# A change to a kernel

A Trainium2 kernel in raw Bass. Each change is traced through the code before it is run; then its result is given, and at the end why.

## The inputs

The reference program's inputs, by name, type and shape:

~~~text
L0_attn_x: float32 [8, 512, 256]
L0_attn_w_gate: float32 [256, 4]
L0_attn_w_q: float32 [256, 128]
L0_attn_w_k: float32 [4, 256, 128]
L0_attn_w_v: float32 [4, 256, 256]
L0_attn_w_gk1: float32 [4, 256, 16]
L0_attn_w_gk2: float32 [4, 16, 128]
L0_attn_b_gk: float32 [4, 128]
L0_attn_w_ks: float32 [256, 128]
L0_attn_w_vs: float32 [256, 256]
L0_attn_w_gk1s: float32 [256, 16]
L0_attn_w_gk2s: float32 [16, 128]
L0_attn_b_gks: float32 [128]
L0_attn_w_g: float32 [256, 256]
L0_attn_w_o: float32 [256, 256]
L0_attn_norm_w: float32 [64]
L0_ffn_Ws: float32 [256, 8]
L0_ffn_bs: float32 [8]
L0_ffn_W1: float32 [8, 256, 1024]
L0_ffn_b1: float32 [8, 1024]
L0_ffn_W2: float32 [8, 1024, 256]
L0_ffn_b2: float32 [8, 256]
~~~

## The kernel

This version passes the check below. Parts that the changes do not touch are left out, as marked.

~~~python
from contextlib import ExitStack
from itertools import product
import concourse.bass as bass
from concourse import mybir
F32 = mybir.dt.float32
BF16 = mybir.dt.bfloat16
F16 = mybir.dt.float16
I32 = mybir.dt.int32
ALU = mybir.AluOpType
ACT = mybir.ActivationFunctionType
AX = mybir.AxisListType
P = 128
B, S, D = 8, 512, 256
NT = B * S // P
TB = S // P
NH, HDK, HDV = 4, 32, 64
M, CAP = 4, 256
# ... lines 18 to 20 left out
CH = 64
NCH = S // CH
NSH = B
NG = NSH + B * M * CAP // S
# ... lines 25 to 48 left out
def half(c, h):
    at = c if h < 2 else 1 - c
    return slice(CH * at, CH * at + CH)
def routed(g):
    return FIRST <= g < NG - 1
def step_of(s, first):
    b, odd = divmod(s - first, 2)
    return b if not odd and 0 <= b < B else None
def build(nc, x, w_gate, w_q, w_k, w_v, w_gk1, w_gk2, b_gk, w_ks, w_vs, w_gk1s, w_gk2s, b_gks, w_g, w_o,
# ... lines 58 to 64 left out
    with ExitStack() as ctx:
# ... lines 66 to 73 left out
        bank = [attn[:, i, :] for i in range(4)] + [t[:, :] for t in flat]
# ... lines 75 to 77 left out
        after = sb("after", [P, P])
# ... lines 79 to 135 left out
        wq = dv("wq", [P, 2, P])
# ... lines 137 to 145 left out
        eq = dv("eq", [P, S])
        ek = dv("ek", [P, S])
        fe = dv("fe", [P, 2, NCH])
        qd = dv("qd", [P, S])
        kd = dv("kd", [P, S])
        kt = dv("kt", [P, TB, P])
        vv = dv("vv", [P, 2, TB, D])
        am = dv("am", [P, NH, TB, CH])
        vst = dv("vst", [P, NCH, HDV])
        tst = dv("tst", [P, NCH, HDV])
# ... lines 156 to 200 left out
        one_hot = lambda lo, n: gs[:, :, :].rearrange("p t d -> p (t d)")[:, lo:lo + E * n * NT // 2].bitcast(F16).rearrange(
# ... lines 202 to 208 left out
        w_room = [at[:, 4096 * h:4096 * h + 4096] for at in (xT_flat, gs_flat) for h in range(2)]
# ... lines 210 to 234 left out
        d_z = sem("d_z"); d_k = sem("d_k"); d_q = sem("d_q"); d_v = sem("d_v")
        d_y = sem("d_y"); d_soft = sem("d_soft"); d_g = sem("d_g")
        d_scan = sem("d_scan"); d_lo = sem("d_lo"); d_dec = sem("d_dec")
        d_f = sem("d_f"); d_ek = sem("d_ek"); d_eq = sem("d_eq"); d_kd = sem("d_kd"); d_qd = sem("d_qd")
        d_kp = sem("d_kp"); d_kt = sem("d_kt"); d_s = sem("d_s"); d_am = sem("d_am"); d_vs = sem("d_vs")
        d_u = sem("d_u"); d_chain = sem("d_chain"); d_t = sem("d_t"); d_o = sem("d_o"); d_ob = sem("d_ob")
# ... lines 241 to 245 left out
        f_on = sem("f_on"); f_on2 = sem("f_on2"); f_tp = sem("f_tp"); f_ont = sem("f_ont")
        f_y = sem("f_y"); f_x1 = sem("f_x1"); out_st = sems("out_st", 2)
        f_st = sem("f_st"); f_mv = sem("f_mv"); f_lnv = sem("f_lnv"); f_rstd = sem("f_rstd")
        f_shift = sem("f_shift"); f_xn2 = sem("f_xn2"); xp_st = sem("xp_st"); f_tp2 = sem("f_tp2"); f_xt2 = sem("f_xt2")
        f_l = sem("f_l"); f_l8 = sem("f_l8")
# ... lines 251 to 266 left out
        def _(pool):
# ... lines 268 to 272 left out
            def select(ap, pattern, base, mult, op=ALU.is_ge, fill=0.0):
                step(nc.gpsimd.affine_select(out=ap, in_=ap, compare_op=op, fill=fill, base=base,
                                             pattern=pattern, channel_multiplier=mult))
# ... lines 276 to 294 left out
            for c in range(2):
                select(causal[CH * c:CH * c + CH, :], [[1, CH]], 0, -1)
            rstd_a(3)
            step(nc.gpsimd.memset(rmask[:, :], 1.0))
            step(nc.gpsimd.memset(rmask[:, :].rearrange("p (c t) -> p c t", c=NCH)[:, :, CH // 2:CH // 2 + 1], 0.0))
            for h in range(2):
                step(nc.gpsimd.iota(ibuf[:, (B // 2) * h:(B // 2) * h + (B // 2), :, :],
                                    pattern=[[0, (B // 2)], [0, TB], [CAP, M]],
                                    base=CAP - 1, channel_multiplier=0))
# ... lines 304 to 312 left out
            for m in range(M):
                step(nc.gpsimd.memset(keyw[:, m:m + 1], float(M - m)))
            step(nc.gpsimd.memset(am[:, :, :, :], 0.0))
# ... lines 316 to 321 left out
            moves = list(product(range(TB), range(2)))
            def scatter(b, lo, hi):
                for j, k in moves[lo:hi]:
                    t = b * TB + j
                    nc.gpsimd.indirect_dma_start(
                        x_c[b], bass.IndirectOffsetOnAxis(sidx[:, k, t:t + 1], 0), xn[:, t, :], None,
                        bounds_check=MROWS - 1, oob_is_err=False).then_inc(scat[b % 2], 16)
            def gather_back(b, lo, hi):
                for j, k in moves[lo:hi]:
                    t = b * TB + j
                    nc.gpsimd.indirect_dma_start(
                        og[:, b % 2, k, j, :], None, o_m[b],
                        bass.IndirectOffsetOnAxis(gidx[:, k, t:t + 1], 0),
                        bounds_check=MROWS - 1, oob_is_err=False).then_inc(f_g[b % 2], 16)
            pool.wait_ge(r_idx, 4)
            pool.wait_ge(zero_st, 16 * B)
# ... lines 338 to 349 stand in the diff
                pool.wait_ge(d_st[(last - 1) % 2], 16 * ((last - 1) // 2 + 1))
# ... lines 351 to 364 stand in the diff
            for b in range(LAST):
                scatter_slot(b, b + 3)
            pool.wait_ge(scat[0], 16 * 2 * TB * (B // 2))
            pool.wait_ge(scat[1], 16 * 2 * TB * (B // 2 - 1))
            gather_slot(0, 10)
# ... lines 370 to 388 left out
            for e in range(E):
# ... lines 390 to 393 left out
                for j in range(JT):
                    pool.wait_ge(e_ye, JT * e + j + 1)
                    nc.gpsimd.indirect_dma_start(
                        outf, bass.IndirectOffsetOnAxis(idxs[:, e, j:j + 1], 0), ye[:, e % 2, j, :], None,
                        bounds_check=B * S - 1, oob_is_err=True, compute_op=ALU.add).then_inc(e_st, 16)
            pool.wait_ge(e_st, 16 * JT * E)
        @block.sync
        def _(sp):
# ... lines 402 to 417 left out
            def clear_rooms(lo, hi):
                for b in range(lo, hi):
# ... lines 420 to 428 left out
            sp.dma_start(wq[:, :, :], kp(w_q)).then_inc(w_in, 16)
# ... lines 430 to 433 left out
            for h in range(2):
                sp.dma_start(nwc[HDV * h:HDV * h + HDV, :], norm_w.rearrange("(n a) -> n a", a=1)).then_inc(w_in2, 16)
# ... lines 436 to 450 left out
            def store_group(g):
                if g == NG - 1:
                    return
                sp.wait_ge(d_ob, g + 1)
                n = g - FIRST
                rows = o_m[n // 2][S * (n % 2):S * (n % 2) + S, :] if routed(g) else o_s[S * g:S * g + S, :]
# ... lines 457 to 474 left out
            def store_out(b):
                sp.wait_ge(f_x1, 2 * b + 2)
# ... lines 477 to 482 left out
            for s in range(NG):
                if routed(s + 3):
                    load_group(s + 3)
                if step_of(s, 15) is not None:
                    store_out(step_of(s, 15))
                if step_of(s, 12) is not None:
                    load_xr(step_of(s, 12))
                if s >= 1:
                    store_group(s - 1)
                if step_of(s, 10) is not None:
                    load_osh(step_of(s, 10))
                if step_of(s, 15) is not None:
                    store_xp(step_of(s, 15))
# ... lines 496 to 509 left out
            sp.wait_ge(d_v, 2 * NG)
# ... lines 511 to 523 left out
        def _(act):
# ... lines 525 to 570 left out
            def values(g, h):
                act.wait_ge(d_v, 2 * g + h + 1)
                if g >= 2:
                    act.wait_ge(d_o, g - 1)
                nc.scalar.activation(vv[:, g % 2, 2 * h:2 * h + 2, :],
                                     bank[7].rearrange("p (j d) -> p j d", j=2), ACT.Copy).then_inc(d_vs, 1)
# ... lines 577 to 585 left out
            def group_out(g):
                act.wait_ge(d_o, g + 1)
                if g >= 2:
                    act.wait_ge(d_st[g % 2], 16 * (g // 2))
                rows = ob[:, g % 2, :, :].rearrange("p j (h v) -> p h j v", h=NH)
                heads = attn[:, :, 0:TB * HDV].rearrange("p h (j v) -> p h j v", j=TB)
                nc.scalar.activation(rows[:, 0:2, :, :], heads[:, 0:2, :, :], ACT.Copy)
                for c in range(2):
                    ins = nc.scalar.activation(rows[CH * c:CH * c + CH, 2:4, :, :],
                                               heads[half(c, 2), 2:4, :, :], ACT.Copy)
                ins.then_inc(d_ob, 1)
            def keys_in(g):
                act.wait_ge(d_kp, g + 1)
                if g >= 1:
                    act.wait_ge(d_u, g)
                nc.scalar.activation(kt[:, :, :].rearrange("p j c -> p (j c)"), bank[5], ACT.Copy).then_inc(d_kt, 1)
            def decays(g):
                lo, hi = slice(0, CH // 2), slice(CH // 2, CH)
# ... lines 604 to 606 left out
                    act.wait_ge(d_t, g - 1)
                nc.scalar.activation(fe[:, g % 2, 0:NCH - 1].unsqueeze(2),
                                     chunks(cum[:, :])[:, 1:NCH, CH // 2 - 1:CH // 2], ACT.Exp, scale=1.0 / GN)\
                    .then_inc(d_f, 1)
                if g >= 1:
# ... lines 612 to 618 stand in the diff
                ins.then_inc(d_eq, 1)
            def squares(b):
                act.wait_ge(f_oa, b + 1)
                nc.scalar.activation(osq, oa, ACT.Square).then_inc(f_sq, 1)
            def head_rstd(b):
                act.wait_ge(f_hs, b + 1)
                nc.scalar.activation(hl[:, :], hs[:, :], ACT.Ln, bias=epst[:, 0:1], scale=1.0 / HDV)\
# ... lines 626 to 641 left out
            def out_t(b, at=(0, 1)):
                for k in range(2):
                    act.wait_ge(f_tp, 2 * b + k + 1)
                    nc.scalar.activation(ont[:, k, :], bank[at[k]], ACT.Copy).then_inc(f_ont, 1)
            def norm_t(b):
                for k in range(2):
                    act.wait_ge(f_tp2, 2 * b + k + 1)
                    nc.scalar.activation(xn2t[:, k, :], bank[2 + k], ACT.Copy).then_inc(f_xt2, 1)
# ... lines 650 to 655 left out
            def group_out_last():
                rows = ob[:, (NG - 1) % 2, :, :].rearrange("p j (h v) -> p h j v", h=NH)
                heads = attn[:, :, 0:TB * HDV].rearrange("p h (j v) -> p h j v", j=TB)
                act.wait_ge(d_o, NG)
                act.wait_ge(d_st[(NG - 1) % 2], 16 * ((NG - 1) // 2))
                for q in range(2):
                    j = slice(2 * q, 2 * q + 2)
                    nc.scalar.activation(rows[:, 0:2, j, :], heads[:, 0:2, j, :], ACT.Copy)
                    for c in range(2):
                        ins = nc.scalar.activation(rows[CH * c:CH * c + CH, 2:4, j, :],
                                                   heads[half(c, 2), 2:4, j, :], ACT.Copy)
                    ins.then_inc(d_ob, 1)
# ... lines 668 to 670 left out
            def head_rstd_half(h):
                at = slice(2 * NH * h, 2 * NH * h + 2 * NH)
                act.wait_ge(f_hs, LAST + h + 1)
                nc.scalar.activation(hl[:, at], hs[:, at], ACT.Ln, bias=epst[:, 0:1], scale=1.0 / HDV)\
                    .then_inc(f_hl, 1)
                act.wait_ge(f_hl, LAST + h + 1)
                nc.scalar.activation(hr[:, at], hl[:, at], ACT.Exp, scale=-0.5).then_inc(f_hr, 1)
            def row_rstd_half(h):
                at = slice(2 * h, 2 * h + 2)
                act.wait_ge(f_mv, LAST * TB + 2 * h + 2)
                nc.scalar.activation(lnv[:, at], mv[:, at, 1], ACT.Ln, bias=epst[:, 0:1]).then_inc(f_lnv, 1)
                act.wait_ge(f_lnv, LAST + h + 1)
                nc.scalar.activation(rstd[:, at], lnv[:, at], ACT.Exp, scale=-0.5).then_inc(f_rstd, 1)
# ... lines 684 to 688 left out
            def out_t_half(h):
                act.wait_ge(f_tp, 2 * LAST + h + 1)
                nc.scalar.activation(half_cols(ont, h), by_k(bank[h]), ACT.Copy).then_inc(f_ont, 1)
            def norm_t_half(h):
                act.wait_ge(f_tp2, 2 * LAST + h + 1)
# ... lines 694 to 702 stand in the diff
                    group_out(s - 1)
                if route is not None:
                    norm2(route)
                if head is not None:
                    squares(head)
                if turn is not None:
                    out_t(turn)
                if route is not None:
                    norm_t(route)
                if s < NG:
                    keys_in(s)
                    values(s, 1)
                if routed(s + 2):
                    rows_in(s + 2, 0)
                if s + 1 < NG:
# ... lines 718 to 723 stand in the diff
                    row_rstd(stats)
            group_out_last()
            out_t(LAST - 1, (4, 7))
            row_rstd(LAST - 2)
            norm2(LAST - 2)
# ... lines 729 to 748 left out
            def rows_t(e, r):
                for k in range(2):
                    act.wait_ge(e_tp, 2 * e + k + 1)
                    nc.scalar.activation(xet[:, r, k, :], bank[k][:, :], ACT.Copy).then_inc(e_xt, 1)
            def e_slot(e, r, first, last, col):
                if not first:
                    act.wait_ge(e_y, JT * (e - 1))
                for f in range(FT):
# ... lines 757 to 759 left out
                    if f == 3 and not last:
                        rows_t(e + 1, 1 - r)
            rows_t(0, 0)
            for e in range(E):
                e_slot(e, e % 2, e < 2, e == E - 1, lambda f: slice(e * FT + f, e * FT + f + 1))
        @block.vector
        def _(dve):
            def stats_a(b):
# ... lines 768 to 775 left out
                nc.vector.tensor_scalar(vare[:, b % 2, :], mva[:, b % 2, :, 1], EPS, None, ALU.add).then_inc(a_var, 1)
            def norm_a(b):
                dve.wait_ge(a_rstd, b + 1)
                for j in range(TB):
                    nc.vector.tensor_scalar(xn[:, b * TB + j, :], xa[:, b % 4, j, :], mva[:, b % 2, j, 0:1],
                                            rstda[:, b % 2, j:j + 1], ALU.subtract, ALU.mult).then_inc(a_xn, 1)
# ... lines 782 to 806 left out
            def probabilities():
                dve.wait_ge(r_exp, 1)
                step(nc.vector.tensor_reduce(rs[1][:, :], rt[1][:, :, :], AX.X, ALU.add))
                step(nc.vector.reciprocal(rs[2][:, :], rs[1][:, :]))
                step(nc.vector.tensor_tensor(rt[2][:, :, :], rt[1][:, :, :], per_m(rs[2][:, :]), ALU.mult))
            def top(k):
# ... lines 813 to 816 left out
                step(nc.vector.tensor_tensor(rt[6][:, :, :], rt[3][:, :, :], keyb, ALU.mult))
                step(nc.vector.tensor_reduce(rs[5][:, :], rt[6][:, :, :], AX.X, ALU.max))
                step(nc.vector.tensor_tensor(pick[k][:, :, :], rt[6][:, :, :], per_m(rs[5][:, :]), ALU.is_equal))
                if k == 0:
                    step(nc.vector.scalar_tensor_tensor(rt[7][:, :, :], pick[0][:, :, :], -4.0, prob[:, :, :],
                                                        ALU.mult, ALU.add))
                else:
                    nc.vector.tensor_tensor(rt[8][:, :, :], pick[0][:, :, :], pick[1][:, :, :], ALU.add)\
                        .then_inc(r_rout, 1)
                    step(nc.vector.tensor_tensor(rs[6][:, :], value[0][:, :], value[1][:, :], ALU.add))
                    step(nc.vector.reciprocal(rs[7][:, :], rs[6][:, :]))
            def room():
                dve.wait_ge(r_suf, 1)
                suf = bank[4][:, 0:NT * M].rearrange("p (t m) -> p t m", m=M)
                step(nc.vector.tensor_scalar(rt[0][:, :, :], suf, float(CAP - 1), None, ALU.is_le))
# ... lines 832 to 834 left out
            def assign(k):
                step(nc.vector.tensor_tensor(rt[2][:, :, :], pick[k][:, :, :], rt[0][:, :, :], ALU.mult))
                step(nc.vector.tensor_reduce(rs[8][:, :], rt[2][:, :, :], AX.X, ALU.add))
                step(nc.vector.tensor_tensor(rt[3][:, :, :], rt[2][:, :, :], rt[1][:, :, :], ALU.mult))
                step(nc.vector.tensor_reduce(rs[9][:, :], rt[3][:, :, :], AX.X, ALU.add))
                step(nc.vector.tensor_tensor(rs[10][:, :], value[k][:, :], rs[7][:, :], ALU.mult))
                step(nc.vector.tensor_tensor(wt[:, k, :], rs[10][:, :], rs[8][:, :], ALU.mult))
                nc.vector.tensor_copy(gidx[:, k, :], rs[9][:, :]).then_inc(r_idx, 1)
                step(nc.vector.tensor_scalar(rs[10][:, :], rs[8][:, :], -OUT_OF_RANGE, OUT_OF_RANGE,
                                             ALU.mult, ALU.add))
                step(nc.vector.tensor_tensor(rs[11][:, :], rs[10][:, :], rs[9][:, :], ALU.add))
# ... lines 846 to 853 left out
            def gate_in(g):
                dve.wait_ge(d_z, g + 1)
                z = bank[4]
                if not routed(g):
                    ins = nc.vector.tensor_scalar(ybuf[:, :], z, bcol[:, SHARED:SHARED + 1], None, ALU.add)
                else:
                    m = pieces(g)[0][0]
                    ins = nc.vector.tensor_tensor(ybuf[:, :].rearrange("p (m t) -> p m t", m=2),
                                                  z.rearrange("p (m t) -> p m t", m=2),
# ... lines 863 to 869 stand in the diff
                    am[:, :, :, :],
                    causal[:, :].bitcast(I32).unsqueeze(1).unsqueeze(1).to_broadcast([P, NH, TB, CH]),
                    attn[:, :, 0:TB * CH].rearrange("p h (j t) -> p h j t", j=TB)).then_inc(d_am, 1)
            def gate_log(g):
                dve.wait_ge(d_soft, 3 * g + 3)
                nc.vector.scalar_tensor_tensor(ybuf[:, :], ybuf[:, :], 0.0, zln[:, :], ALU.min, ALU.subtract)\
                    .then_inc(d_g, 1)
            def states(g):
                dve.wait_ge(d_u, g + 1)
                dve.wait_ge(d_f, g + 1)
                heads = [lo // CH for _, lo, _ in pieces(g)]
                for c in range(NCH - 1):
                    u = bank[5 + c % 2][:, CH * (c // 2):CH * (c // 2) + CH]
# ... lines 883 to 886 left out
                    else:
                        chained(nc.vector.scalar_tensor_tensor(vst[:, c, :], vst[:, c - 1, :],
                                                               fe[:, g % 2, c - 1:c], u, ALU.mult, ALU.add))
                if g >= 1:
                    dve.wait_ge(d_o, g)
                nc.vector.tensor_tensor(tst[:, 1:NCH, :], vst[:, 0:NCH - 1, :],
                                        fe[:, g % 2, 0:NCH - 1].unsqueeze(2).to_broadcast([P, NCH - 1, HDV]),
                                        ALU.mult).then_inc(d_t, 1)
            def scan(g):
# ... lines 896 to 899 left out
                nc.vector.tensor_tensor_scan(cum[:, :], rmask[:, :], ybuf[:, :], 0.0, ALU.mult, ALU.add)\
                    .then_inc(d_scan, 1)
            def distances(g):
                lo, hi = slice(0, CH // 2), slice(CH // 2, CH)
# ... lines 904 to 906 left out
                mid = cum_c[:, :, CH // 2 - 1:CH // 2]
                nc.vector.tensor_tensor(dec_c[:, :, lo], cum_c[:, :, lo], mid.to_broadcast([P, NCH, CH // 2]),
                                        ALU.subtract).then_inc(d_lo, 1)
                nc.vector.tensor_scalar(dec_c[:, :, hi], cum_c[:, :, hi], -GATED, None, ALU.max)
                dve.wait_ge(d_lo, g + 1)
                nc.vector.tensor_scalar(dec_c[:, :, lo], dec_c[:, :, lo], GATED, None, ALU.min).then_inc(d_dec, 1)
            def decayed_keys(g):
# ... lines 914 to 928 stand in the diff
            def combine(b):
                dve.wait_ge(f_sh[b % 2], 16 * (b // 2 + 1))
                sh = osh[b % 2]
                dve.wait_ge(f_g[b % 2], 16 * 2 * TB * (b // 2 + 1))
                if b:
                    dve.wait_ge(f_tp, 2 * b)
                for j in range(TB):
                    t = b * TB + j
                    nc.vector.scalar_tensor_tensor(oa[:, j, :], og[:, b % 2, 0, j, :], wt[:, 0, t:t + 1],
                                                   sh[:, j, :], ALU.mult, ALU.add).then_inc(f_a0, 1)
                for j in range(TB):
                    t = b * TB + j
                    dve.wait_ge(f_a0, t + 1)
                    ins = nc.vector.scalar_tensor_tensor(oa[:, j, :], og[:, b % 2, 1, j, :], wt[:, 1, t:t + 1],
                                                         oa[:, j, :], ALU.mult, ALU.add)
                ins.then_inc(f_oa, 1)
            def head_squares(b):
                dve.wait_ge(f_sq, b + 1)
                nc.vector.tensor_reduce(hs[:, :], osq.rearrange("p j (h v) -> p (j h) v", h=NH),
                                        AX.X, ALU.add).then_inc(f_hs, 1)
            def gated(b):
                dve.wait_ge(f_hr, b + 1)
                nc.vector.tensor_tensor(on.rearrange("p j (h v) -> p (j h) v", h=NH),
                                        oa.rearrange("p j (h v) -> p (j h) v", h=NH),
                                        hr[:, :].unsqueeze(2).to_broadcast([P, TB * NH, HDV]), ALU.mult)\
                    .then_inc(f_on, 1)
                dve.wait_ge(f_on, b + 1)
                nc.vector.tensor_tensor(on2, on, gs[:, b * TB:b * TB + TB, :], ALU.mult).then_inc(f_on2, 1)
            def residual(b):
                dve.wait_ge(x_re[b % 2], 16 * (b // 2 + 1))
                for q in range(2):
                    dve.wait_ge(f_y, 2 * b + q + 1)
                    at = x1[:, b % 2, 2 * q:2 * q + 2, :]
                    nc.vector.tensor_tensor(at, bank[q if b < LAST - 1 else 5 + q].rearrange("p (j d) -> p j d", j=2), at, ALU.add)\
                        .then_inc(f_x1, 1)
            def row_stats(b):
                dve.wait_ge(f_x1, 2 * b + 2)
# ... lines 966 to 972 left out
            def norm_shift(b):
                dve.wait_ge(f_rstd, b + 1)
                nc.vector.scalar_tensor_tensor(shift[:, :], mv[:, :, 0], -1.0, rstd[:, :], ALU.mult, ALU.mult)\
                    .then_inc(f_shift, 1)
            def router(b):
                dve.wait_ge(f_l, b + 1)
                nc.vector.tensor_tensor(l8[:, b * TB:b * TB + TB, :],
                                        bank[2 if b < LAST - 3 else 4][:, 0:TB * E].rearrange("p (j e) -> p j e", e=E),
                                        bsb[:, :].unsqueeze(1).to_broadcast([P, TB, E]), ALU.add).then_inc(f_l8, 1)
            def combine_half(h):
                dve.wait_ge(d_ob, NG + h)
# ... lines 984 to 986 left out
                for j in (2 * h, 2 * h + 1):
                    t = LAST * TB + j
                    nc.vector.scalar_tensor_tensor(oa[:, j, :], og[:, LAST % 2, 0, j, :], wt[:, 0, t:t + 1],
                                                   ob[:, (NG - 1) % 2, j, :], ALU.mult, ALU.add).then_inc(f_a0, 1)
                for j in (2 * h, 2 * h + 1):
                    t = LAST * TB + j
                    dve.wait_ge(f_a0, t + 1)
                    ins = nc.vector.scalar_tensor_tensor(oa[:, j, :], og[:, LAST % 2, 1, j, :], wt[:, 1, t:t + 1],
                                                         oa[:, j, :], ALU.mult, ALU.add)
                ins.then_inc(f_oa, 1)
            def head_squares_half(h):
                dve.wait_ge(f_sq, LAST + h + 1)
                nc.vector.tensor_reduce(hs[:, 2 * NH * h:2 * NH * h + 2 * NH],
                                        osq[:, 2 * h:2 * h + 2, :].rearrange("p j (h v) -> p (j h) v", h=NH),
                                        AX.X, ALU.add).then_inc(f_hs, 1)
            def gated_half(h):
                at = slice(2 * h, 2 * h + 2)
                dve.wait_ge(f_hr, LAST + h + 1)
                nc.vector.tensor_tensor(on[:, at, :].rearrange("p j (h v) -> p (j h) v", h=NH),
                                        oa[:, at, :].rearrange("p j (h v) -> p (j h) v", h=NH),
                                        hr[:, 2 * NH * h:2 * NH * h + 2 * NH].unsqueeze(2)
                                        .to_broadcast([P, 2 * NH, HDV]), ALU.mult).then_inc(f_on, 1)
                dve.wait_ge(f_on, LAST + h + 1)
                t = LAST * TB + 2 * h
                nc.vector.tensor_tensor(on2[:, at, :], on[:, at, :], gs[:, t:t + 2, :], ALU.mult).then_inc(f_on2, 1)
            def residual_half(h):
# ... lines 1013 to 1015 left out
                at = x1[:, LAST % 2, 2 * h:2 * h + 2, :]
                nc.vector.tensor_tensor(at, bank[5 + h].rearrange("p (j d) -> p j d", j=2), at, ALU.add)\
                    .then_inc(f_x1, 1)
            def row_stats_half(h):
                dve.wait_ge(f_x1, 2 * LAST + h + 1)
# ... lines 1021 to 1026 left out
            def norm_shift_half(h):
                at = slice(2 * h, 2 * h + 2)
                dve.wait_ge(f_rstd, LAST + h + 1)
                nc.vector.scalar_tensor_tensor(shift[:, at], mv[:, at, 0], -1.0, rstd[:, at], ALU.mult, ALU.mult)\
                    .then_inc(f_shift, 1)
            def router_half(h):
                dve.wait_ge(f_l, LAST + h + 1)
                t = LAST * TB + 2 * h
                nc.vector.tensor_tensor(l8[:, t:t + 2, :],
                                        bank[4 if h == 0 else 7][:, 0:2 * E].rearrange("p (j e) -> p j e", e=E),
                                        bsb[:, :].unsqueeze(1).to_broadcast([P, 2, E]), ALU.add).then_inc(f_l8, 1)
# ... lines 1038 to 1043 left out
            for s in range(NG):
                head, turn, out_, stats, shift_, logit = (step_of(s, f) for f in (11, 12, 13, 14, 15, 16))
# ... lines 1046 to 1050 left out
                if s + 1 < NG:
# ... lines 1052 to 1064 left out
                if shift_ is not None:
# ... lines 1066 to 1123 left out
            dve.wait_ge(f_l8, B + 1)
# ... lines 1125 to 1142 left out
            def search(n, r):
# ... lines 1144 to 1160 left out
                nc.vector.scalar_tensor_tensor(add4[:, :], digit4[:, :], 1.0, steps[:, r, 0:1],
                                               ALU.mult, ALU.mult).then_inc(s_add, 1)
# ... lines 1163 to 1186 left out
            nc.vector.tensor_tensor(place[:, 0, :], place[:, 0, :], place[:, 2, :], ALU.add).then_inc(s_place, 1)
            dve.wait_ge(s_back, 1)
            et = lambda a: a.rearrange("p (e t) -> p e t", e=E)
            sstep(nc.vector.tensor_scalar(et(posi[:, :]), bank[2][:, 0:NT * E].rearrange("p (t e) -> p e t", e=E),
                                          -1.0, None, ALU.add))
# ... lines 1192 to 1195 left out
            def low_digits(q, c):
                e = slice(EG * q, EG * q + EG)
                return nc.vector.scalar_tensor_tensor(ohb[:, e, c, :], et(digit_f[:, 1, :])[:, e, :], float(c),
                                                      et(token[:, :])[:, e, :], ALU.is_equal, ALU.mult)
            def high_digits(q, c):
                e = slice(EG * q, EG * q + EG)
                return nc.vector.tensor_scalar(oha[:, e, c, :], et(digit_f[:, 0, :])[:, e, :], float(c), None,
# ... lines 1203 to 1206 left out
            def token_list(q):
                dve.wait_ge(s_sel, q + 1)
                nc.vector.tensor_scalar(idxs[:, EG * q:EG * q + EG, :], attn[:, 0:EG, 8 * q:8 * q + JT], float(B * S // 2),
                                        None, ALU.add).then_inc(s_list, 1)
# ... lines 1211 to 1233 left out
            for e in range(E):
# ... lines 1235 to 1239 left out
                for j in range(JT):
                    n = JT * e + j
                    dve.wait_ge(e_y, n + 1)
                    nc.vector.tensor_tensor(yb[:, j, :], bank[6 + j % 2][:, 0:D], b2b[:, e, :], ALU.add)\
# ... lines 1244 to 1249 left out
                    nc.vector.tensor_scalar(ye[:, r, j, :], yb[:, j, :], gcol[:, e, j:j + 1], None,
                                            ALU.mult).then_inc(e_ye, 1)
        @block.tensor
        def _(pe):
# ... lines 1254 to 1306 left out
            def mm(out_, l, r, a=True, z=True):
                return nc.tensor.matmul(out_, l, r, start=a, stop=z, skip_group_check=True)
            def columns(g, k, lo, hi):
                return xt[:, (g - FIRST) % 2, k, lo:hi] if routed(g) else xT[:, shared_batch(g), k, lo:hi]
            def channels(dst, w, g):
                for m, lo, hi in pieces(g):
                    for k in range(2):
                        ins = mm(dst[:, lo:hi], w(m)[:, k, :], columns(g, k, lo, hi), k == 0, k == 1)
                return ins
            def gate(g):
                if routed(g):
# ... lines 1318 to 1322 left out
                channels(bank[4], lambda m: wz[:, m, :, :], g).then_inc(d_z, 1)
            def keys(g):
                if g >= 1:
                    pe.wait_ge(d_t, g)
                channels(bank[5], lambda m: wk[:, m, :, :], g).then_inc(d_k, 1)
# ... lines 1328 to 1334 stand in the diff
                for j in (2 * h, 2 * h + 1):
                    m = [p[0] for p in pieces(g) if p[1] <= P * j < p[2]][0]
                    for k in range(2):
                        ins = mm(bank[7][:, D * (j % 2):D * (j % 2) + D], columns(g, k, P * j, P * j + P),
                                 wv[:, m, k, :], k == 0, k == 1)
                ins.then_inc(d_v, 1)
            def rows_t(g, k):
                n = g - FIRST
                if k == 0:
                    pe.wait_ge(d_in[n % 2], 16 * (n // 2 + 1))
                    pe.wait_ge(d_y, g)
                else:
                    pe.wait_ge(d_xt, 2 * n + 1)
                for j in range(TB):
                    ins = nc.tensor.transpose(bank[4][:, P * j:P * j + P], xin[:, n % 2, j, P * k:P * k + P],
                                              ident[:, :])
                ins.then_inc(d_xp, 1)
            def keys_t(g):
                pe.wait_ge(d_kd, g + 1)
# ... lines 1354 to 1383 stand in the diff
                    for h in range(NH):
                        for c in range(2):
                            if 2 * j + c in ends:
                                continue
                            s = slice(CH * c, CH * c + CH)
                            r = slice(HDK * h, HDK * h + HDK)
                            ins = mm(bank[5 + c][r, CH * j:CH * j + CH], kt[s, j, r],
# ... lines 1391 to 1400 stand in the diff
                        if n in heads:
                            continue
# ... lines 1403 to 1417 stand in the diff
                pe.wait_ge(d_y, 3)
                cnt = bank[4][:, 0:NT * M]
                rflat = rt[8][:, :, :].rearrange("p t m -> p (t m)")
                nc.tensor.matmul(cnt, after[:, :], rflat, start=True, stop=False, skip_group_check=True)
                r4 = rflat.rearrange("p (b j m) -> p b j m", b=B, m=M)
                c4 = cnt.rearrange("p (b j m) -> p b j m", b=B, m=M)
                for d in range(1, TB):
                    ins = nc.tensor.matmul(c4[:, :, 0:TB - d, :], ones[:, :], r4[:, :, d:TB, :], start=False,
                                           stop=(d == TB - 1), skip_group_check=True)
                ins.then_inc(r_suf, 1)
            def turned(b, at=(0, 1)):
                pe.wait_ge(f_on2, b + 1)
                if b:
                    pe.wait_ge(f_x1, 2 * b)
                for k in range(2):
                    for j in range(TB):
                        ins = nc.tensor.transpose(bank[at[k]][:, P * j:P * j + P], on2[:, j, P * k:P * k + P],
                                                  ident[:, :])
                    ins.then_inc(f_tp, 1)
            def project(b, at=0):
# ... lines 1438 to 1440 left out
                pe.wait_ge(f_ont, 2 * b + 2)
                for j in range(TB):
                    for k in range(2):
                        ins = mm(bank[at + j // 2][:, D * (j % 2):D * (j % 2) + D], ont[:, k, P * j:P * j + P],
# ... lines 1445 to 1447 left out
            def norm_t(b):
                pe.wait_ge(f_xn2, b * TB + TB)
                if 1 <= b < LAST - 2:
                    pe.wait_ge(f_l8, b)
                if b >= 1:
                    pe.wait_ge(f_xt2, 2 * b)
# ... lines 1454 to 1458 left out
            def route(b, at=2):
                pe.wait_ge(f_xt2, 2 * b + 2)
                if b:
                    pe.wait_ge(f_l8, b)
                for j in range(TB):
                    for k in range(2):
                        ins = mm(bank[at][:, E * j:E * j + E], xn2t[:, k, P * j:P * j + P], wsb[:, k, :],
                                 k == 0, k == 1)
                ins.then_inc(f_l, 1)
            def turned_half(h):
                pe.wait_ge(f_on2, LAST + h + 1)
                pe.wait_ge(f_ont, 2 * LAST)
# ... lines 1471 to 1475 left out
            def project_half(h):
                pe.wait_ge(f_ont, 2 * LAST + h + 1)
                pe.wait_ge(f_x1, 2 * LAST)
                for j in range(2):
                    for k in range(2):
                        ins = mm(bank[5 + h][:, D * j:D * j + D], ont[:, k, P * (2 * h + j):P * (2 * h + j) + P],
                                 wo[:, k, :], k == 0, k == 1)
                ins.then_inc(f_y, 1)
            def norm_t_half(h):
                pe.wait_ge(f_xn2, LAST * TB + 2 * h + 2)
                pe.wait_ge(f_xt2, 2 * LAST)
# ... lines 1487 to 1491 left out
            def route_half(h):
                pe.wait_ge(f_xt2, 2 * LAST + h + 1)
                pe.wait_ge(f_l8, LAST)
                for j in range(2):
                    for k in range(2):
                        ins = mm(bank[4 if h == 0 else 7][:, E * j:E * j + E],
                                 xn2t_of[LAST][:, k, P * (2 * h + j):P * (2 * h + j) + P], wsb[:, k, :],
# ... lines 1499 to 1513 stand in the diff
                    turned(step_of(s, 12))
                if step_of(s, 13) is not None:
                    project(step_of(s, 13))
                if step_of(s, 15) is not None:
# ... lines 1518 to 1534 stand in the diff
            route(LAST - 3, 4)
            pe.wait_ge(d_ob, NG + 1)
            norm_t(LAST - 2)
            turned_half(0)
            turned_half(1)
            route(LAST - 2, 4)
# ... lines 1541 to 1543 left out
            route(LAST - 1, 4)
# ... lines 1545 to 1548 left out
            pe.wait_ge(f_l8, B + 1)
# ... lines 1550 to 1554 left out
            with pe.Fori(0, 15) as i:
                pe.wait_ge(s_cmp, i + 1)
                mm(bank[1][:, 0:3], same_b[:, :], reached[:, 0:3]).then_inc(s_cnt, 1)
            pe.wait_ge(s_incl, 2)
            pe.wait_ge(c_step, CONST_STEPS + 2)
            mm(bank[1][:, 4:6], below[:, :], incl[:, :, NT * E - 1:NT * E].rearrange("p k a -> p (k a)"), True, False)
            mm(bank[1][:, 5:6], same[:, :], incl[:, 0, NT * E - 1:NT * E], False, True).then_inc(s_offs, 1)
# ... lines 1562 to 1565 left out
            for q in range(2):
                e = slice(EG * q, EG * q + EG)
                pe.wait_ge(s_oh, q + 1)
                for t in range(NT):
                    ins = mm(bank[3 + q][:, 0:EG * LO], oha[:, e, :, t].rearrange("p e c -> p (e c)"),
# ... lines 1571 to 1573 left out
                for r in range(4):
                    for i in range(EG):
                        at = slice(32 * i, 32 * i + 32)
                        ins = mm(bank[i][32 * r:32 * r + 32, 8 * q:8 * q + JT], ident[at, at],
                                 cidx[at, q, :].rearrange("p (e j r) -> p e r j", e=EG, r=4)[:, i, r, :])
# ... lines 1579 to 1581 left out
            def rows_t(e):
                pe.wait_ge(e_x[e % 3], 16 * JT * (e // 3 + 1))
                if e >= 1:
                    pe.wait_ge(e_xt, 2 * e)
                if e >= 2:
                    pe.wait_ge(e_h, FT * (e - 1))
                for k in range(2):
                    for j in range(JT):
                        ins = nc.tensor.transpose(bank[k][:, P * j:P * j + P], xe[:, e % 3, j, P * k:P * k + P],
                                                  ident[:, :])
                    ins.then_inc(e_tp, 1)
            def hidden(e, r):
                pe.wait_ge(e_w[e % NW], 32 * (e // NW + 1))
                pe.wait_ge(e_xt, 2 * e + 2)
                for f in range(FT):
                    if e or f >= 4:
                        pe.wait_ge(e_gl, FT * e + f - 3)
                    for k in range(2):
                        ins = mm(bank[2 + f % 4][:, :], w1s[e % NW][:, k, P * f:P * f + P], xet[:, r, k, :],
                                 k == 0, k == 1)
                    ins.then_inc(e_h, 1)
                    if f == 3 and e + 1 < E:
                        rows_t(e + 1)
            def output(e, r):
                pe.wait_ge(e_gl, FT * e + FT)
                for j in range(JT):
# ... lines 1608 to 1610 left out
                    for f in range(FT):
                        ins = mm(bank[6 + j % 2][:, 0:D], ht[:, r, f, P * j:P * j + P], w2s[e % NW][:, f, :],
                                 f == 0, f == FT - 1)
                    ins.then_inc(e_y, 1)
            rows_t(0)
# ... lines 1616 to 1630 left out
def kernel(**inputs):
# ... lines 1632 to 1641 left out
    for i, (shape, dtype) in enumerate(_OUTS):
        dt = _mybir.dt.from_np(_np.dtype(dtype))
        args.append(nc.dram_tensor(f"out_{i}_dram", shape, dt, kind="ExternalOutput").ap())
    build(nc, *args)
    r = _run(nc, [arrays], core_ids=[0])
    got = tuple(r.results[0][f"out_{i}_dram"] for i in range(len(_OUTS)))
    return got[0]
~~~

## The check

Each version is built for the chip and then run in the instruction-level simulator with its race detector on. The run must end, and the outputs must be finite and agree with the reference within bounds. A version can fail by a data race, a semaphore race, a deadlock, NaN or inf, wrong values, a read of memory that it has not written, or a refusal by the build. The simulator fills memory that was never written with NaN and refuses most reads of bytes that still belong to an earlier tile. The race detector takes semaphore waits and drains, with what follows from them, as order. Queue order serves between TensorE's matmuls and transposes, except in the row-tile case below; on another engine it does not order a compute instruction's write after an earlier compute instruction's read, whatever the distance. It also counts as data races, when nothing orders them, two engines on one PSUM bank and 32-partition quadrant, reads included; two matmuls from different row tiles of one tiling mode into one bank and quadrant; and two Pool instructions in which different Q7 cores both read or both write the same 16 partitions, the cores being counted from each operand's start partition. A wait on an engine's compute instruction covers its earlier compute instructions. Most reads of SBUF or PSUM bytes last written under another tensor's name are refused, padding included.

## Change 1, to the kernel above

~~~diff
--- before.py
+++ after.py
@@ -338,12 +338,14 @@
             def scatter_slot(b, s):
                 if b >= 2:
                     pool.wait_ge(scat[b % 2], 16 * 2 * TB * (b // 2))
-                pool.wait_ge(d_u, s)
+                pool.wait_ge(d_o, s)
                 scatter(b, 0, 3)
-                pool.wait_ge(d_o, s)
-                scatter(b, 3, 6)
-                pool.wait_ge(d_q, s + 1)
-                scatter(b, 6, 8)
+                pool.wait_ge(d_s, 2 * s + 1)
+                scatter(b, 3, 5)
+                pool.wait_ge(d_s, 2 * s + 2)
+                scatter(b, 5, 7)
+                pool.wait_ge(d_u, s + 1)
+                scatter(b, 7, 8)
             def gather_slot(b, s):
                 last = FIRST + 2 * b + 1
                 pool.wait_ge(d_st[last % 2], 16 * (last // 2 + 1))
@@ -351,14 +353,16 @@
                 if b >= 2:
                     pool.wait_ge(f_oa, b - 1)
                 if b < LAST:
-                    pool.wait_ge(d_u, s)
+                    pool.wait_ge(d_o, s)
                     gather_back(b, 0, 3)
-                    pool.wait_ge(d_o, s)
-                    gather_back(b, 3, 6)
-                    pool.wait_ge(d_q, s + 1)
-                    gather_back(b, 6, 8)
+                    pool.wait_ge(d_s, 2 * s + 1)
+                    gather_back(b, 3, 5)
+                    pool.wait_ge(d_s, 2 * s + 2)
+                    gather_back(b, 5, 7)
+                    pool.wait_ge(d_u, s + 1)
+                    gather_back(b, 7, 8)
                 else:
-                    pool.wait_ge(d_q, NG)
+                    pool.wait_ge(d_q, 2 * NG)
                     gather_back(b, 0, 2)
                     pool.wait_ge(d_u, NG)
                     gather_back(b, 2, 8)
@@ -612,7 +616,7 @@
                     act.wait_ge(d_kd, g)
                 nc.scalar.activation(ek[:, :], dec[:, :], ACT.Exp, scale=-1.0 / GN).then_inc(d_ek, 1)
                 if g >= 1:
-                    act.wait_ge(d_qd, g)
+                    act.wait_ge(d_qd, 2 * g)
                 for half_, at in ((lo, dec), (hi, cum)):
                     ins = nc.scalar.activation(chunks(eq[:, :])[:, :, half_], chunks(at[:, :])[:, :, half_], ACT.Exp,
                                                scale=1.0 / GN)
@@ -694,9 +698,9 @@
                 nc.scalar.activation(half_cols(xn2t_of[LAST], h), by_k(bank[2 + h]), ACT.Copy).then_inc(f_xt2, 1)
             softplus(0)
             decays(0)
+            values(0, 0)
             for s in range(NG):
                 head, turn, route, stats = (step_of(s, f) for f in (11, 12, 15, 14))
-                values(s, 0)
                 if s + 1 < NG:
                     softplus(s + 1)
                 if 1 <= s <= NG:
@@ -718,6 +722,8 @@
                     decays(s + 1)
                 if routed(s + 2):
                     rows_in(s + 2, 1)
+                if s + 1 < NG:
+                    values(s + 1, 0)
                 if head is not None:
                     head_rstd(head)
                 if stats is not None:
@@ -863,7 +869,7 @@
                                                   bcol[:, m:m + 2].unsqueeze(2).to_broadcast([P, 2, CAP]), ALU.add)
                 ins.then_inc(d_y, 1)
             def masked(g):
-                dve.wait_ge(d_s, g + 1)
+                dve.wait_ge(d_s, 2 * g + 2)
                 if g >= 1:
                     dve.wait_ge(d_o, g)
                 nc.vector.copy_predicated(
@@ -914,15 +920,17 @@
                 dve.wait_ge(d_ek, g + 1)
                 dve.wait_ge(d_k, g + 1)
                 if g >= 1:
-                    dve.wait_ge(d_s, g)
+                    dve.wait_ge(d_s, 2 * g)
                 nc.vector.tensor_tensor(kd[:, :], bank[5], ek[:, :], ALU.mult).then_inc(d_kd, 1)
             def decayed_queries(g):
                 dve.wait_ge(d_eq, g + 1)
-                dve.wait_ge(d_q, g + 1)
                 if g >= 1:
                     dve.wait_ge(d_o, g)
-                nc.vector.scalar_tensor_tensor(qd[:, :], bank[6], float(HDK) ** -0.5, eq[:, :],
-                                               ALU.mult, ALU.mult).then_inc(d_qd, 1)
+                for part in range(2):
+                    dve.wait_ge(d_q, 2 * g + part + 1)
+                    t = slice(CAP * part, CAP * part + CAP)
+                    nc.vector.scalar_tensor_tensor(qd[:, t], bank[6][:, t], float(HDK) ** -0.5, eq[:, t],
+                                                   ALU.mult, ALU.mult).then_inc(d_qd, 1)
             def head_weights():
                 dve.wait_ge(w_in2, 16 * W_IN2)
                 nc.vector.tensor_scalar(wo[:, :, :], wo[:, :, :], nwc[:, 0:1], None, ALU.mult).then_inc(wo_n, 1)
@@ -1328,7 +1336,11 @@
             def queries(g):
                 if g >= 1:
                     pe.wait_ge(d_t, g)
-                channels(bank[6], lambda m: wq[:, :, :], g).then_inc(d_q, 1)
+                for part in range(2):
+                    t = slice(CAP * part, CAP * part + CAP)
+                    for k in range(2):
+                        ins = mm(bank[6][:, t], wq[:, k, :], columns(g, k, t.start, t.stop), k == 0, k == 1)
+                    ins.then_inc(d_q, 1)
             def values(g, h):
                 if g or h:
                     pe.wait_ge(d_vs, 2 * g + h)
@@ -1354,30 +1366,35 @@
                 for j in range(TB):
                     ins = nc.tensor.transpose(bank[5][:, P * j:P * j + P], kd[:, P * j:P * j + P], ident[:, :])
                 ins.then_inc(d_kp, 1)
-            def scores(g):
-                pe.wait_ge(d_qd, g + 1)
-                if g >= 1:
-                    pe.wait_ge(d_ob, g)
-                turn, out_, route, logit = (step_of(g, f) for f in (12, 13, 15, 16))
-                if turn is not None:
-                    pe.wait_ge(f_ont, 2 * turn + 2)
-                if out_ is not None:
-                    pe.wait_ge(f_x1, 2 * out_ + 2)
-                if route is not None:
-                    pe.wait_ge(f_xt2, 2 * route + 2)
-                if logit is not None:
-                    pe.wait_ge(f_l8, logit + 1)
-                for j, h, c, lo in product(range(TB), range(NH), range(2), range(2)):
-                    lo = lo * CH // 2
-                    s = slice(P * j + CH * c + lo, P * j + CH * c + lo + CH // 2)
-                    t = slice(P * j + CH * c + lo, P * j + CH * c + CH)
-                    to = slice(CH * c + lo, CH * c + lo + CH // 2)
-                    r = slice(HDK * h, HDK * h + HDK)
-                    ins = mm(bank[h][to, CH * j + lo:CH * j + CH], kd[r, s], qd[r, t])
+            def scores(g, part):
+                pe.wait_ge(d_qd, 2 * g + part + 1)
+                if part == 0:
+                    if g >= 1:
+                        pe.wait_ge(d_ob, g)
+                    turn, out_, route, logit = (step_of(g, f) for f in (12, 13, 15, 16))
+                    if turn is not None:
+                        pe.wait_ge(f_ont, 2 * turn + 2)
+                    if out_ is not None:
+                        pe.wait_ge(f_x1, 2 * out_ + 2)
+                    if route is not None:
+                        pe.wait_ge(f_xt2, 2 * route + 2)
+                    if logit is not None:
+                        pe.wait_ge(f_l8, logit + 1)
+                early, late = slice(0, CH // 2), slice(CH // 2, CH)
+                for j, c in product((2 * part, 2 * part + 1), range(2)):
+                    at = lambda a: slice(P * j + CH * c + a.start, P * j + CH * c + a.stop)
+                    to = lambda a: slice(CH * j + a.start, CH * j + a.stop)
+                    both = slice(0, CH)
+                    for h in range(NH):
+                        r = slice(HDK * h, HDK * h + HDK)
+                        mm(bank[h][CH * c:CH * c + CH, to(late)], kd[r, at(both)], qd[r, at(late)])
+                    for h in range(NH):
+                        r = slice(HDK * h, HDK * h + HDK)
+                        ins = mm(bank[h][CH * c:CH * c + CH // 2, to(early)], kd[r, at(early)], qd[r, at(early)])
                 ins.then_inc(d_s, 1)
             def updates(g):
                 pe.wait_ge(d_kt, g + 1)
-                pe.wait_ge(d_qd, g + 1)
+                pe.wait_ge(d_qd, 2 * g + 2)
                 pe.wait_ge(d_vs, 2 * g + 2)
                 ends = [hi // CH - 1 for _, _, hi in pieces(g)]
                 for j in range(TB):
@@ -1391,10 +1408,15 @@
                                      vv[s, g % 2, j, HDV * h:HDV * h + HDV])
                 ins.then_inc(d_u, 1)
             def outputs(g):
+                pe.wait_ge(d_am, g + 1)
+                for j in range(TB):
+                    for i in range(2):
+                        for c, h in ((0, i), (1, 3 - i), (1, 1 - i), (0, 2 + i)):
+                            s = slice(CH * c, CH * c + CH)
+                            mm(bank[h][half(c, h), HDV * j:HDV * j + HDV], am[s, h, j, :],
+                               vv[s, g % 2, j, HDV * h:HDV * h + HDV], j == 0, True)
                 pe.wait_ge(d_t, g + 1)
-                pe.wait_ge(d_am, g + 1)
                 heads = [lo // CH for _, lo, _ in pieces(g)]
-                opened = set()
                 for j in range(TB):
                     for c in range(2):
                         n = 2 * j + c
@@ -1403,15 +1425,7 @@
                         t = slice(CH * n, CH * n + CH)
                         for h in range(NH):
                             r = slice(HDK * h, HDK * h + HDK)
-                            mm(bank[h][half(c, h), HDV * j:HDV * j + HDV], qd[r, t], tst[r, n, :],
-                               (c, h) not in opened, False)
-                            opened.add((c, h))
-                for j in range(TB):
-                    for i in range(2):
-                        for c, h in ((0, i), (1, 3 - i), (1, 1 - i), (0, 2 + i)):
-                            s = slice(CH * c, CH * c + CH)
-                            ins = mm(bank[h][half(c, h), HDV * j:HDV * j + HDV], am[s, h, j, :],
-                                     vv[s, g % 2, j, HDV * h:HDV * h + HDV], False, True)
+                            ins = mm(bank[h][half(c, h), HDV * j:HDV * j + HDV], qd[r, t], tst[r, n, :], False, True)
                 ins.then_inc(d_o, 1)
             def counts():
                 pe.wait_ge(r_rout, 1)
@@ -1499,15 +1513,16 @@
                                  k == 0, k == 1)
                 ins.then_inc(f_l, 1)
             gate(0)
+            values(0, 0)
             for s in range(NG):
-                values(s, 0)
+                if s >= 1:
+                    updates(s - 1)
                 if s + 1 < NG:
                     gate(s + 1)
                 if s >= 1:
                     outputs(s - 1)
-                if s < NG:
-                    keys(s)
-                    queries(s)
+                keys(s)
+                queries(s)
                 if s >= 1:
                     pe.wait_ge(d_ob, min(s, NG))
                 if step_of(s, 12) is not None:
@@ -1518,17 +1533,19 @@
                     norm_t(step_of(s, 15))
                 if step_of(s, 16) is not None:
                     route(step_of(s, 16))
-                if s < NG:
-                    keys_t(s)
-                    values(s, 1)
-                    if s == 1:
-                        counts()
-                    if routed(s + 2):
-                        rows_t(s + 2, 0)
-                    scores(s)
-                    if routed(s + 2):
-                        rows_t(s + 2, 1)
-                    updates(s)
+                keys_t(s)
+                scores(s, 0)
+                values(s, 1)
+                if routed(s + 2):
+                    rows_t(s + 2, 0)
+                scores(s, 1)
+                if s == 1:
+                    counts()
+                if s + 1 < NG:
+                    values(s + 1, 0)
+                if routed(s + 2):
+                    rows_t(s + 2, 1)
+            updates(NG - 1)
             outputs(NG - 1)
             turned(LAST - 1, (4, 7))
             project(LAST - 1, 5)
~~~

### Trace

1. Hunks in order.
- Pool `scatter_slot`, `gather_slot`: pacing waits on d_o, d_s, d_u; last gather waits `d_q, 2*NG`.
- ACT `decays`: d_qd wait becomes `2*g`.
- ACT loop: `values(s,0)` moves to the end of the previous slot (bank[7] to vv, d_vs).
- DVE `masked`, `decayed_keys`: d_s counts doubled.
- DVE `decayed_queries`: two halves of bank[6], each with its own d_q wait and d_qd increment.
- PE `queries`: two halves into bank[6], d_q +1 each.
- PE `scores`: two parts, new tile shapes into banks 0-3, d_s +1 each.
- PE `updates`: waits `d_qd, 2*g+2`.
- PE `outputs`: am·vv first with start `j == 0`, then qd·tst.
- PE loop: `updates(s-1)` moves to the head of slot s; `values`, `rows_t`, `counts` are reordered.

2. Constants. B·M·CAP/S = 8·4·256/512 = 16, so NG = 24. CAP = 256 fp32 = 1 KiB per partition. A bank is [128, 512] fp32 = 2 KiB. Part 0 is columns 0:256 and part 1 is columns 256:512 of the same bank[6], on all 128 partitions (wq[:, k, :] has 128 columns).

3. Semaphore counts. d_q reaches 2 per group, 48 in all; the Pool wait `2*NG` = 48 is reachable. d_qd is 2 per group: ACT waits 2g (group g-1 complete), `scores` waits 2g+part+1, `updates` waits 2g+2. d_s is 2 per group: `masked` waits 2g+2, `decayed_keys` waits 2g. Every doubled count is matched by its printed waiters.

4. Bank 6, g = 0. Does anything order DVE's part-0 read against PE's part-1 writes?
- PE issues `mm(bank[6][:, 0:256], k=0)`, then k=1, which carries `then_inc(d_q)` → 1.
- PE then issues `mm(bank[6][:, 256:512], k=0)` and k=1 → d_q = 2. No `pe.wait_ge` stands between the parts.
- DVE waits `d_eq, 1`, then `d_q, 2*0+0+1` = 1, then reads `bank[6][:, 0:256]`.
- d_q ≥ 1 covers only the first two matmuls.
- Could `d_eq ≥ 1` cover more? It comes from ACT `decays(0)`, issued before the ACT loop, right after `softplus(0)`. It rests on the gate chain d_z, d_y, d_soft, d_g, d_scan, d_dec. `gate(0)` precedes `queries(0)` on PE, so that chain does not cover the part-1 matmuls.
- Could an earlier DVE wait cover them? The DVE loop order is left out. `decayed_keys(0)` waits `d_k, 1`, and `keys(0)` precedes `queries(0)`. `masked(0)` waits d_s ≥ 2, which needs d_qd ≥ 2, so it must follow `decayed_queries(0)`.
- In the other direction, PE's first wait on d_qd is in `scores(0,0)`, after both parts.
So the DVE read of bank 6 and the PE writes of columns 256:512 are unordered and share bank 6 in all four quadrants. The Trainium skill, PSUM — Partial Sum Buffer, states that a different address in the same bank and quadrant still collides, and that guards go by bank and quadrant. The check counts such a pair as a data race.

5. Same place, later trips. At g = 12, DVE waits `d_o, 12` (`outputs(11)`, before `queries(12)` on PE) and d_q ≥ 25, while part 1 increments to 26. At g = 23 it waits d_q ≥ 47 against 48. A wait on later PE work of slot g, such as f_tp for `turned`, could stand earlier on DVE only in a few slots, and none exists at g = 0. The gap opens on the first group.

6. Values in bank 6. Part 1's `start` clears the bank's written-bits but not its data. Part 0 has finished accumulating in PE order, so its values survive. The fault is in the ordering alone.

7. `scores`. For c and j, `late` writes partitions 64c:64c+64, columns 64j+32:64j+64. `early` writes partitions 64c:64c+32, columns 64j:64j+32. Key-late against query-early (partitions 64c+32:64c+64, early columns) stays unwritten. The old code skipped the same block: lo = 32 gave only `t` = 32:64. `copy_predicated` with `causal` masks it, and `am` was zeroed by memset. Each h has row tile 32h and its own bank h. Output starts 0 and 64 are legal. The single reader, `masked`, waits for 2g+2, after both parts, so the scores split does not repeat the fault of step 4.

8. `outputs`. For each (c, h), j = 0 opens with start on bank h, quadrants `half(c,h)`; the two c of one h use opposite halves. j = 1..3 find cleared bits and overwrite their columns. qd·tst then adds where bits are set. Head chunks keep the am·vv result alone, which is correct. In bank h and half(c,h), am·vv uses row tile 64c with K = 64, and qd·tst uses row tile 32h with K = 32. These are different tiling modes, outside the row-tile rule as the check words it. WAR against `masked`'s PSUM read closes on `pe.wait_ge(d_am, g+1)`.

9. Deadlock check on the new PE order, slot 1.
- `updates(0)` needs d_kt 1, d_qd 2, d_vs 2; all come from slot 0.
- `gate(2)`: its waits are left out.
- `outputs(0)` needs d_am 1 and d_t 1; `states(0)` needs d_u 1, which comes from `updates(0)` earlier in the slot.
- PE `values(1,0)` at the end of slot 0 waits d_vs 2, which is ACT `values(0,1)`, needing d_v 2 from PE `values(0,1)` earlier in the slot.
- ACT `values(s+1,0)` waits `d_o, s`, from `outputs(s-1)` in slot s.
- ACT `keys_in(s)` waits `d_u, s`, from the head of slot s.
Whether the unprinted DVE order closes a cycle cannot be read from the printed lines. No cycle appears among them.

10. Banks 5 and 6 under `updates(s-1)`. Bank 5's read by ACT is covered by d_kt; bank 6's read is covered by d_qd 2g+2. `keys(s)` and `queries(s)` wait `d_t, s`. vv slot (s+1)%2 was last read by `updates(s-1)` and `outputs(s-1)`, both covered by `d_o, s`.

11. Bank 4. `counts` now follows `rows_t(3,0)` when group 3 is routed. FIRST is left out, so this order cannot be judged. It would in any case come in slot 1, after step 4's pair.

12. Pool. `scatter_slot(b, b+3)` waits d_s up to 2s+2 and d_u s+1. For b = 0 these are d_s 8 and d_u 4, the latter from the head of slot 4. The data waits (scat, d_st, f_oa) are untouched. Later scatters could delay routed loads, but the load waits are left out.

13. Weighing. The pair in step 4 has no ordering in either direction on any schedule and arises in group 0, ahead of every slot-1 or Pool concern. A deadlock from the unprinted orders is only possible and would come later. The forecast is a PSUM bank conflict on bank 6 between DVE's part-0 read and PE's part-1 matmuls, reported as a data race.

Verdict before the run: it fails with a data race (chance of passing: 4 in 100).

### Result

The version failed with a data race.

~~~text
PsumBankConflict: PSUM bank conflict (core 0): DVE READ(bank6) and the earlier PE WRITE(bank6) both use PSUM bank 6, partitions 0-31, and nothing orders them: the earlier instruction is PE instruction #163 and engine DVE is only synchronized with PE instructions through #161.
Prior Instruction I-4655 :  PE Matmult out=[dt.float32@bank6_set+256:[[512, 128], [1, 256]]] in=[dt.float32@xT_set+768:[[8192, 128], [1, 256]], dt.float32@arena_set+128:[[16384, 128], [1, 128]]] start_tensor_calc=False stop_tensor_calc=True tile_size=(128, 128) tile_position=(0, 0)  update:S[d_q]++1
Current Instruction I-2606 : DVE TensorScalarPtr wait:S[d_q]>=1 out=[dt.float32@arena_set+8469:[[16384, 128], [1, 256]]] in=[dt.float32@bank6_set:[[512, 128], [1, 256]], 0.1767766952966369, dt.float32@arena_set+7429:[[16384, 128], [1, 256]]] op0=AluOpType.mult reverse0=False op1=AluOpType.mult reverse1=False apply_transpose=False is_tensor_scalar_addr=False is_scalar_tensor_tensor=True is_tensor_tensor_scan=False negate_second_output=False  update:S[d_qd]++1
~~~

## Trying a fix

Step 4 found this: DVE's wait `d_q >= 1` covers PE only through #161, while matmul #163 writes bank 6 columns 256:512. The repair must order each read of bank 6 after both query halves, count `2 * g + 2`; the split product and scores can stay.

~~~diff
--- before.py
+++ after.py
@@ -927,6 +927,6 @@
                 if g >= 1:
                     dve.wait_ge(d_o, g)
+                dve.wait_ge(d_q, 2 * g + 2)
                 for part in range(2):
-                    dve.wait_ge(d_q, 2 * g + part + 1)
                     t = slice(CAP * part, CAP * part + CAP)
                     nc.vector.scalar_tensor_tensor(qd[:, t], bank[6][:, t], float(HDK) ** -0.5, eq[:, t],
~~~

Count `2 * g + 2` is the increment of part 1's last matmul, so both query halves precede either DVE read. PE issues both halves without waiting on `d_qd` between them, so no cycle arises; `updates(g)` rewrites bank 6 only after `d_qd` reaches `2 * g + 2`. The printed lines show no second slip in banks 0 to 3, 5 or 7. The remaining risk lies in the left-out DVE order and in any unprinted waiter on the doubled counts. Chance of passing: 84 in 100.

The patched version passed the check.

The pass bears out the bank 6 cause and shows that the unprinted DVE order and unprinted waiters bring no failure in the simulator; the patched version was not run on a chip. The patch cures the fault. It gives up the overlap of DVE's part 0 product with PE's part 1 matmuls. The two `d_q` and two `d_qd` increments, the split product and the split scores stay. `queries` is another place to mend, untested: with the per-part `d_q` waits kept, a `pe.wait_ge(d_qd, 2 * g + 1)` between its halves would hold part 1 back until the part 0 read is done. The fix's claim that each read must come after both halves is therefore too strong. Whether that wait would close a cycle depends on the left-out DVE order.

## Why change 1 failed

The Trainium skill, PSUM — Partial Sum Buffer, gives the rule: two engines are kept apart by bank and 32-partition quadrant, not by address. Before the change, `channels(bank[6], ...)` raised `d_q` once, on the group's last matmul, and the single `dve.wait_ge(d_q, g + 1)` covered every write of the group.

A chip is exposed too: for accesses that overlap in time, the skill page reports a collision error, status 1004, and mostly wrong data for the reader, near the edge of the overlap even without the error (not run on a chip).

The trace in hindsight. Step 4 decided it, and its count of g = 0 holds. Its claim that no earlier DVE wait covers part 1 rested partly on left-out lines (the DVE loop, `softplus`); "synchronized with PE instructions through #161" confirms it. Step 5's remark on f_tp rested on the same loop. Steps 9, 11 and 12 left doubts on unprinted waits and FIRST; the patched version keeps those reorderings, the new `scores` and the new `outputs`, and its pass settles the doubts for the simulator only. The trace named no second fault, and the runs showed none.

To carry over. When a matmul result is split into column halves so that VectorE can start on the first half, check whether both halves lie in one PSUM bank and quadrant. If they do, and nothing holds the later matmuls back until the read is done, the reader's wait must cover the last matmul into that bank, not only the matmuls of its own columns.
